# A change to a kernel

A Trainium2 kernel in raw Bass. Each change is traced through the code before it is run; then its result is given, and at the end why.

## The inputs

From the reference program:

~~~python
kernel_name = 'mk_xattn_seq_d2_seqx_r4_9bab84'
~~~

The reference program's inputs, by name, type and shape:

~~~text
x: float32 [8, 256, 256]
ctx_768: float32 [8, 77, 192]
mask_BxS2_if1: int32 [8, 77]
L0_xattn_ln1_g: float32 [4, 256]
L0_xattn_ln1_b: float32 [4, 256]
L0_xattn_w_qkv: float32 [4, 256, 3072]
L0_xattn_w_sa_o: float32 [4, 1024, 256]
L0_xattn_b_sa_o: float32 [4, 256]
L0_xattn_ln2_g: float32 [4, 256]
L0_xattn_ln2_b: float32 [4, 256]
L0_xattn_w_q: float32 [4, 256, 1024]
L0_xattn_w_kv: float32 [4, 192, 2048]
L0_xattn_w_ca_o: float32 [4, 1024, 256]
L0_xattn_b_ca_o: float32 [4, 256]
L0_xattn_ln3_g: float32 [4, 256]
L0_xattn_ln3_b: float32 [4, 256]
L0_xattn_w_ff1: float32 [4, 256, 1024]
L0_xattn_b_ff1: float32 [4, 1024]
L0_xattn_w_ff2: float32 [4, 1024, 256]
L0_xattn_b_ff2: float32 [4, 256]
L1_xattn_Wq: float32 [256, 2048]
L1_xattn_Wk: float32 [192, 2048]
L1_xattn_Wv: float32 [192, 2048]
L1_xattn_Wo: float32 [2048, 256]
L1_xattn_gamma: float32 [256]
L1_xattn_beta: float32 [256]
~~~

## The kernel

This version passes the check below. Parts that the changes do not touch are left out, as marked.

~~~python
from contextlib import ExitStack
import concourse.bass as bass
from concourse import mybir
F32 = mybir.dt.float32
F32R = mybir.dt.float32r
I32 = mybir.dt.int32
ALU = mybir.AluOpType
ACT = mybir.ActivationFunctionType
AX = mybir.AxisListType
P = 128
L = 4
B = 8
S = 256
C = 256
H = 16
D = 64
KC = 77
# ... lines 18 to 22 left out
NPAIR = H // 2
CH = 1024
# ... lines 25 to 31 stand in the diff
A_V = {0: (0, 1), 1: (1, 0), 2: (1, 1), 3: (2, None), 5: (3, None), 7: (0, 0)}
A_VNTH = {0: 1, 1: 2, 2: 3, 3: 4, 5: 6, 7: 7}
# ... lines 34 to 57 left out
QK_AT = [4 * CH, 6 * CH, 7 * CH, 3 * CH]
# ... lines 59 to 68 left out
def build(nc, x, ctx_t, mask, wts, par, rows, rows_f, out):
    with ExitStack() as ctx:
        def sb(name, shape, dt=F32):
            return ctx.enter_context(nc.sbuf_tensor(name, shape, dt))
        def sem(name):
            return ctx.enter_context(nc.semaphore(name))
        w0h, w0l = sb("w0h", [P, 8 * CH], F32R), sb("w0l", [P, 8 * CH], F32R)
        w1h, w1l = sb("w1h", [P, 8 * CH], F32R), sb("w1l", [P, 8 * CH], F32R)
        staged = sb("staged", [P, CH])
# ... lines 78 to 81 left out
        prob = sb("prob", [P, 2, 512])
        with nc.sbuf_tensor("landed", [P, 6 * CH], F32) as landed:
# ... lines 84 to 90 left out
        cTh, cTl = sb("cTh", [P, 2, CW], F32R), sb("cTl", [P, 2, CW], F32R)
# ... lines 92 to 94 left out
        pn = sb("pn", [P, 4])
# ... lines 96 to 114 left out
        def f(ap):
            return ap.bitcast(F32)
        x_in = sem("x_in")
        par_in = sem("par_in")
        pn_in = sem("pn_in")
# ... lines 120 to 124 left out
        stg_in = sem("stg_in")
        w_hi = sem("w_hi")
# ... lines 127 to 133 stand in the diff
        ln_rs = sem("ln_rs")
        ln_nm = sem("ln_nm")
# ... lines 136 to 169 left out
        b_pv = sem("b_pv")
# ... lines 171 to 177 left out
        c_gl = sem("c_gl")
        c_gh = sem("c_gh")
        c_gw = sem("c_gw")
        c_f2 = sem("c_f2")
        c_xr = sem("c_xr")
        f_ms = sem("f_ms")
        f_mb0 = sem("f_mb0")
        f_ab = sem("f_ab")
        f_ah = sem("f_ah")
        f_al = sem("f_al")
        f_sc = sem("f_sc")
        f_mb = sem("f_mb")
# ... lines 190 to 196 left out
        f_pl = sem("f_pl")
# ... lines 198 to 202 left out
        f_tl = sem("f_tl")
        f_st = sem("f_st")
# ... lines 205 to 218 stand in the diff
            pe.matmul(o, wh, ml, start=False, stop=False, skip_group_check=lint)
            return pe.matmul(o, wl, mh, start=False, stop=stop, skip_group_check=lint)
        def mm2_rest(pe, o, w, m, stop, rest):
            (wh, wl), (mh, ml) = w, m
            pe.matmul(o, wh, mh, start=False, stop=False)
            if rest == "moving":
                return pe.matmul(o, wl, mh, start=False, stop=stop)
            return pe.matmul(o, wh, ml, start=False, stop=stop)
        def cols(pair, a, b):
            return pair[0][:, a:b], pair[1][:, a:b]
        W0, W1 = (w0h, w0l), (w1h, w1l)
# ... lines 230 to 265 left out
        def ln_rstd(pool, n):
            pool.wait_ge(ln_mv, n + 1)
            pool.tensor_tensor(vare[:, :], mv[:, :, 1], eps[:, :].to_broadcast([P, 2]), ALU.add).then_inc(ln_ve, 1)
            pool.wait_ge(ln_ve, n + 1)
            pool.tensor_tensor(rstd[:, :], vare[:, :], half[:, :], ALU.pow).then_inc(ln_rs, 1)
# ... lines 271 to 297 left out
        def ln_hi(act, use, free=pj_free):
# ... lines 299 to 303 left out
        def first_dst(k):
            return cols(W0, (4 + k) * CH, (5 + k) * CH)
        def split_half(pool, reg, dst, before, i):
# ... lines 307 to 309 left out
            src = staged[:, half_ * 512:(half_ + 1) * 512]
            if isinstance(dst, int):
                hi, lo = (w[:, dst + half_ * 512:dst + half_ * 512 + 512] for w in reg)
            else:
                hi, lo = (w[:, bass.ds(dst + half_ * 512, 512)] for w in reg)
# ... lines 315 to 317 left out
            if half_:
                last.then_inc(w_lo, 1)
        def split_piece(pool, reg, dst, before, i):
            n, half_ = before + i // 4, i // 2 % 2
            src = staged[:, half_ * 512:(half_ + 1) * 512]
            if isinstance(dst, int):
                hi, lo = (w[:, dst + half_ * 512:dst + half_ * 512 + 512] for w in reg)
            else:
                hi, lo = (w[:, bass.ds(dst + half_ * 512, 512)] for w in reg)
            if i % 2 == 0:
                if half_ == 0:
                    pool.wait_ge(stg_in, (n - 2) * 16)
                pool.tensor_tensor(hi, src, ones[:, :].to_broadcast([P, 512]), ALU.mult).then_inc(w_hi, 1)
                return
            pool.wait_ge(w_hi, n * 2 + half_ + 1)
            last = pool.tensor_tensor(lo, src, f(hi), ALU.subtract)
            if half_:
                last.then_inc(w_lo, 1)
        def high_half(i):
            at = 4 * CH + i * 512
            return staged[:, i % 2 * 512:i % 2 * 512 + 512], cols(W0, at, at + 512)
        def high_hi(act, l, i):
# ... lines 340 to 342 left out
            act.activation(hi, src, ACT.Copy).then_inc(w_hi, 1)
        def high_lo(pool, l, i):
            src, (hi, lo) = high_half(i)
            pool.wait_ge(w_hi, (l * PER_LAYER + PER_LAYER) * 2 + i + 1)
# ... lines 347 to 352 stand in the diff
        def low_hi(act, l, i):
            src, (hi, lo) = low_half(i)
            if i % 2 == 0:
                act.wait_ge(stg_in, (l * PER_LAYER + NA_HIGH + i // 2 - 2) * 16)
            act.activation(hi, src, ACT.Copy).then_inc(w_hi, 1)
        def low_lo(pool, l, i):
            src, (hi, lo) = low_half(i)
            pool.wait_ge(w_hi, (l * PER_LAYER + NA_HIGH) * 2 + i + 1)
            last = pool.tensor_tensor(lo, src, f(hi), ALU.subtract)
            if i % 2:
                last.then_inc(w_lo, 1)
        def a_qk_pe(pe, i, use, ln):
            pe.wait_ge(pj_free, use - 1 + GIVEN)
            pe.wait_ge(ln_hT, ln + GIVEN)
            at = QK_AT[i // 2] + (i % 2) * 512
# ... lines 368 to 373 left out
        def a_qk_act(act, i, use):
            act.wait_ge(pj_full, use)
            act.activation(qkh[:, i % 2, 0:S], pj[:, 0:S], ACT.Copy, scale=SCALE)
            act.activation(qkh[:, i % 2, S:2 * S], pj[:, S:2 * S], ACT.Copy).then_inc(pj_hi, 1)
# ... lines 378 to 401 left out
        def a_v_act(act, v, use):
            hi, lo, src = v_parts(v)
            act.wait_ge(v_full, use)
            act.activation(hi, src, ACT.Copy).then_inc(v_hi, 1)
        def a_v_dve(dve, v, use):
            hi, lo, src = v_parts(v)
            dve.wait_ge(v_hi, use)
            dve.tensor_tensor(lo, src, f(hi), ALU.subtract).then_inc(v_free, 1)
        def a_slot_pe(pe, a, s, mode, b0=None, c1=None):
            new, old = mode != "tail", (lambda k: s - k >= 0 or mode != "first")
            at = lambda k: old(k) and (new or s - k < 0)
# ... lines 413 to 429 left out
            def turn(j, k=1):
                pe.wait_ge(a_nm, N(k, j))
                if old(k + 1):
                    pe.wait_ge(a_pl, N(k + 1, j))
                for kt in range(2):
                    for q in range(2):
                        last = pe.transpose(pt[j][:, kt * S + q * P:kt * S + (q + 1) * P],
                                            prob[:, j, q * S + kt * P:q * S + (kt + 1) * P], ident[:, :])
                last.then_inc(a_tp, 1)
# ... lines 439 to 505 left out
        def a_slot_act(act, a, s, mode, b0=None):
            new, old = mode != "tail", (lambda k: s - k >= 0 or mode != "first")
            at = lambda k: old(k) and (new or s - k < 0)
            N = lambda k, j: a.heads + (s - k) * 2 + j + 1
            def hi(j):
# ... lines 511 to 516 left out
            def halves_meet(k, j):
                act.wait_ge(a_pv, N(k, j))
                src, dst = (slice(D, P), slice(0, D)) if j == 0 else (slice(0, D), slice(D, P))
# ... lines 520 to 579 left out
        def a_slot_dve(dve, a, s, mode, b, b0=None):
            new, old = mode != "tail", (lambda k: s - k >= 0 or mode != "first")
            at = lambda k: old(k) and (new or s - k < 0)
# ... lines 583 to 878 left out
        def b_slot_act(act, a, p, mode):
# ... lines 880 to 895 left out
            if old(3) and (new or p - 3 < 0):
# ... lines 897 to 899 left out
                for j in range(2):
                    src, dst = (slice(D, P), slice(0, D)) if j == 0 else (slice(0, D), slice(D, P))
# ... lines 902 to 923 left out
        def b_slot_dve(dve, a, p, mode, b):
# ... lines 925 to 931 left out
            before = (b, p - 1) if p else (b - 1, 7)
# ... lines 933 to 965 left out
        def context_to_fixed(dve, b, free, value):
            dve.wait_ge(free, value)
            for src, dst in ((cTh, cbh), (cTl, cbl)):
                last = dve.tensor_copy(dst, f(src[:, :, b * KP:(b + 1) * KP]) if isinstance(b, int)
                                       else f(src[:, :, bass.ds(b * KP, KP)]))
            last.then_inc(ctx_b, 1)
        def b_slot_pool(pool, a, p, mode, b, l):
# ... lines 973 to 980 left out
            if old(4) and (new or p - 4 < 0):
                if old(6):
                    pool.wait_ge(b_op, N(6))
                else:
                    pool.wait_ge(a_op, a.own - 5 + p)
# ... lines 986 to 994 left out
        g_raw = [prob[:, 0, 0:S], prob[:, 0, S:2 * S], prob[:, 1, 0:S], prob[:, 1, S:2 * S]]
# ... lines 996 to 1001 stand in the diff
            def project():
                mm_, i = (m - 3) % 8, (m - 3) % 4
                pe.wait_ge(c_gw, N(3))
                if mm_ == 0 and mode != "first":
                    pe.wait_ge(c_xr, a.t)
                elif mm_ == 0:
                    pe.wait_ge(b_ot, a.own * 2)
# ... lines 1009 to 1013 left out
                last.then_inc(c_f2, 1)
# ... lines 1015 to 1019 left out
            if new:
                pe.wait_ge(ln_hT, a.lns + 1 + GIVEN)
                if old(4):
                    pe.wait_ge(c_gl, N(4))
                elif m < 2:
                    pe.wait_ge(b_ex, a.own - 1 + m)
                else:
                    pe.wait_ge(b_pl, a.own - 3 + m)
# ... lines 1028 to 1032 left out
            if b0:
                b_out_pe(pe, b0, m, "tail")
            if projects and m > 0:
# ... lines 1036 to 1048 stand in the diff
            else:
# ... lines 1050 to 1068 stand in the diff
                ln_apply(dve, following(b, mode), a.lns + 1)
            if m == 5:
                if mode == "last":
                    dve.wait_ge(pn_in, a.l * 16 + 32)
                ln_raw(dve, 0 if mode == "last" else 2, a.uses + 1)
        def c_slot_dve(dve, a, m, mode, b):
# ... lines 1075 to 1090 stand in the diff
                pool.wait_ge(ln_nm, a.lns + 1)
                add_bias(pool, b, 2)
            if m == (0 if mode == "last" else 6):
# ... lines 1094 to 1099 stand in the diff
                for p in range(0 if b else begin, 8):
                    slot(a, p, "first" if b == 0 else "last" if b == B - 1 else "steady", b)
        def batches(eng, stage, l, slot, begin=0):
            def at(b):
# ... lines 1104 to 1116 left out
        KOH, PAIRC = 312, 4 * KC
        G_COLS = HF * KOH
        VO_AT = 2 * G_COLS
# ... lines 1120 to 1146 stand in the diff
                         .rearrange("p (r c) -> p r c", r=2)).then_inc(f_ms, 16)
            with sp.Fori(0, B) as b:
                sp.wait_ge(f_y, b + 1)
                sp.dma_start(out[bass.ds(b, 1), :, :].rearrange("o (q p) c -> p (o q) c", p=P), yout[:, :, :])\
                    .then_inc(out_done, 16)
            sp.wait_ge(out_done, 16 * B + 16)
        def unit_evac_act(act, u, n, dst):
            act.wait_ge(f_ab, u + 1)
            act.activation(dst[0], f1[u % 4][:, 0:n], ACT.Copy).then_inc(f_ah, 1)
        def unit_evac_dve(dve, u, n, dst):
            dve.wait_ge(f_ah, u + 1)
            dve.tensor_tensor(dst[1], f1[u % 4][:, 0:n], f(dst[0]), ALU.subtract).then_inc(f_al, 1)
        def product_dst(u):
# ... lines 1160 to 1168 stand in the diff
        def vo_dst(i):
            return [w[0:KC, VO_AT + i * 512:VO_AT + (i + 1) * 512] for w in W0]
        def halves(eng, before, slot):
            for hb in range(2):
                before(hb)
                for k in range(4):
                    slot(4 * hb, 0, k, "first")
                with eng.Fori(1, 4) as b4:
# ... lines 1177 to 1184 stand in the diff
                for c in range(2):
                    for q in range(2):
# ... lines 1187 to 1223 stand in the diff
                        pe.wait_ge(f_tl, t + 1)
                    if old(2):
                        pe.wait_ge(f_mb, N(2))
                    q, hh, m = k % 2, k // 2, k % 2
                    for c in range(2):
                        g = [w[:, c * G_COLS + hh * 4 * KOH:c * G_COLS + (hh + 1) * 4 * KOH]
                             .rearrange("p (h n) -> p h n", h=4)[:, :, span(b4 * KP, KP)] for w in W0]
                        last = mm3(pe, sc[m][:, 0:KOH],
# ... lines 1232 to 1238 stand in the diff
                        pe.wait_ge(f_pl, N(3))
                    for h in range(4):
                        last = pe.transpose(pt[m][0:KC, h * P:(h + 1) * P],
                                            prob[:, m, h * KC:(h + 1) * KC], ident[:, :])
                    last.then_inc(f_tp, 1)
                if new:
# ... lines 1245 to 1248 left out
                    m = [[w[:, 4096 + k * 1024:4096 + (k + 1) * 1024].rearrange("p (h e c) -> p h e c", h=2, e=2)
                          [:, :, e, :] for w in W1] for e in range(2)]
# ... lines 1251 to 1257 stand in the diff
                    pe.wait_ge(fv_al, t * 4 - (4 if k < 2 else 0) + 2 * hh + 2)
                    if kk == 0 and (mode != "first" or t):
# ... lines 1260 to 1267 left out
                if new and k == 2:
                    pe.wait_ge(f_tl, t + 1)
                    turn(t + 1)
            halves(pe, before, slot)
        def final_act(act):
# ... lines 1273 to 1290 stand in the diff
            def slot(t, b4, k, mode):
                new, old = mode != "tail", (lambda j: k - j >= 0 or mode != "first")
                N = lambda j: t * 4 + (k - j) + 1
                if old(1) and (new or k < 1):
                    m = (k - 1) % 2
                    act.wait_ge(f_tp, N(1))
                    if old(3):
                        act.wait_ge(f_op, N(3))
                    act.activation(pth[0:KC, m, :], pt[m][0:KC, :], ACT.Copy).then_inc(f_ph, 1)
                if not new:
                    return
                if k == 3:
                    act.wait_ge(f_sc, N(0))
                    x_hi(t + 1)
                m = k % 2
                act.wait_ge(f_nb, N(0))
                for h in range(4):
                    v = prob[:, m, h * KC:(h + 1) * KC]
                    last = act.activation(v, v, ACT.Exp, bias=nbias[:, m, h:h + 1], scale=SCALE_F,
                                          accum_out=psums[:, m, h:h + 1])
                last.then_inc(f_ex, 1)
                act.wait_ge(fv_ab, N(0))
                if mode != "first" or t:
                    act.wait_ge(f_op, t * 4 - (2 if k < 2 else 0))
                act.activation(vo_dst(k)[0], pv[k % 2][0:KC, :], ACT.Copy).then_inc(fv_ah, 1)
            halves(act, before, slot)
        def final_dve(dve):
            def x_copy(t):
                dve.tensor_copy(norm[:, :, :], xs(t)).then_inc(f_xc, 1)
            def x_lo(t):
# ... lines 1321 to 1335 stand in the diff
            dve.wait_ge(f_ms, 32)
# ... lines 1337 to 1344 stand in the diff
                N = lambda j: t * 4 + (k - j) + 1
                if old(1) and (new or k < 1):
# ... lines 1347 to 1350 left out
                    hi, lo = vo_dst((k - 1) % 4)
# ... lines 1352 to 1358 stand in the diff
                    m = k % 2
# ... lines 1360 to 1364 left out
                    dve.tensor_tensor(v, sc[m][:, 0:KOH].rearrange("p (h k) -> p h k", h=4)[:, :, 0:KC],
                                      bias, ALU.add).then_inc(f_mb, 1)
                    dve.wait_ge(f_mb, N(0))
# ... lines 1368 to 1375 left out
                if old(1) and (new or k < 1):
                    m = (k - 1) % 2
                    dve.wait_ge(f_ph, N(1))
                    dve.tensor_tensor(ptl[0:KC, m, :], pt[m][0:KC, :], f(pth[0:KC, m, :]), ALU.subtract)\
                        .then_inc(f_pl, 1)
# ... lines 1381 to 1385 left out
                if k == 2 and mode != "first":
# ... lines 1387 to 1392 left out
                    dve.memset(pace[:, :], 0.0)
# ... lines 1394 to 1407 stand in the diff
                                                        GB[:, 1, :], ALU.mult, ALU.add)
                    last.then_inc(f_y, 1)
            halves(dve, before, slot)
        def final_pool(pool):
            def slot(t, b4, k, mode):
                new, old = mode != "tail", (lambda j: k - j >= 0 or mode != "first")
                if old(1) and (new or k < 1):
                    m = (k - 1) % 2
                    v = prob[:, m, 0:PAIRC].rearrange("p (h k) -> p h k", h=4)
                    pool.wait_ge(f_rc, t * 4 + k)
# ... lines 1418 to 1425 stand in the diff
            sp.sem_inc(out_done, 16)
            xin = x.rearrange("b (q p) c -> p b q c", p=P)
            sp.dma_start(xres[:, 0:1, :, :], xin[:, 0:1, :, :]).then_inc(x_in, 16)
            sp.dma_start(staged[:, :], wts[0, :, :]).then_inc(stg_in, 16)
            sp.dma_start(landed[:, 4 * CH:5 * CH], wts[1, :, :]).then_inc(first_in[0], 16)
            for e, raw in enumerate((ctx_raw0, ctx_raw1)):
                sp.dma_start(raw, ctx_t[e, :, :]).then_inc(ctx_in, 16)
            sp.dma_start(landed[:, 5 * CH:6 * CH], wts[2, :, :]).then_inc(first_in[1], 16)
            sp.dma_start(landed[:, 3 * CH:4 * CH], wts[3, :, :]).then_inc(first_in[2], 16)
            sp.dma_start(xres[:, 1:2, :, :], xin[:, 1:2, :, :]).then_inc(x_next, 16)
            sp.wait_ge(w_lo, 1)
            sp.dma_start(staged[:, :], wts[NA_HIGH, :, :]).then_inc(stg_in, 16)
            sp.dma_start(xres[:, 2:B, :, :], xin[:, 2:B, :, :]).then_inc(x_rest, 16)
            def stage(a, b):
                with sp.Fori(a, b) as k:
                    sp.wait_ge(w_lo, k)
                    sp.dma_start(staged[:, :], wts[bass.ds(k, 1), :, :].rearrange("o p n -> p (o n)"))\
                        .then_inc(stg_in, 16)
            for l in range(L):
                base = l * PER_LAYER + NA_HIGH
                stage(base + 1, base + 13)
                for b in range(B):
                    for p in range(NPAIR):
                        k_fetch(sp, l, b, p)
                        if b % 2 and p == 6:
# ... lines 1451 to 1456 stand in the diff
        def _(pe):
            pe.wait_ge(setup_g, 2)
            ln_turn(pe, 1, 0, vb, v_full, v_free)
            pe.wait_ge(w_lo, 1)
            a_qk_pe(pe, 0, 1, 1)
            pe.wait_ge(w_lo, 2)
            a_v_pe(pe, A_V[7], 2, 1)
            for l in range(L):
# ... lines 1465 to 1472 left out
                a, c0 = At(pe, l, B, 1), At(pe, l, 0, 2)
                pe.wait_ge(w_lo, l * PER_LAYER + NA_HIGH + NA_LOW + NB + NC)
# ... lines 1475 to 1479 left out
                if l + 1 < L:
                    pe.wait_ge(w_lo, (l + 1) * PER_LAYER + NA_HIGH)
                    a_qk_pe(pe, 0, a.uses + 1, a.lns + 1)
                c_slot_pe(pe, a, 1, "tail")
                if l + 1 < L:
# ... lines 1485 to 1491 stand in the diff
            def params(l):
                act.dma_start(pk[:, :], par[l, :, 4:20])\
# ... lines 1494 to 1497 left out
            act.dma_start(pn[:, :], par[0, :, 0:4]).then_inc(pn_in, 16)
# ... lines 1499 to 1501 left out
            for k in (1, 2, 3):
                act.wait_ge(first_in[k - 1], 16)
                if k == 1:
                    act.wait_ge(w_hi, 2)
                act.activation(first_dst(k)[0], landing[(None, 6, 7, 0)[k]], ACT.Copy).then_inc(w_hi, 2)
            a_qk_act(act, 0, 1)
            a_v_act(act, A_V[7], 2)
            act.wait_ge(setup_g, 4)
            act.activation(cTh[64:P, 1, :], f(cTl[64:P, 1, :]), ACT.Copy).then_inc(setup_g, 1)
            for l in range(L):
                if l:
                    act.wait_ge(xb, 24 * l)
# ... lines 1514 to 1520 stand in the diff
                a, c0 = At(act, l, B, 1), At(act, l, 0, 2)
                for m in range(3):
                    b_slot_act(act, a, m, "tail")
                    c_slot_act(act, c0, m, "first")
                b_batches(act, 2, l, lambda a, m, mode, b: c_slot_act(act, a, m, mode), 3)
                act.activation(warm[:, :], eps[:, :], ACT.Exp)
                if l + 1 < L:
# ... lines 1528 to 1534 stand in the diff
            dve.sem_inc(pj_free, GIVEN)
# ... lines 1536 to 1545 left out
            hi, lo = first_dst(0)
            dve.tensor_copy(hi, staged[:, :]).then_inc(w_hi, 2)
            ln_apply(dve, 0, 0)
            dve.wait_ge(w_hi, 2)
            dve.tensor_tensor(lo, staged[:, :], f(hi), ALU.subtract).then_inc(w_lo, 1)
            dve.wait_ge(pn_in, 16)
            ln_raw(dve, 0, 1, vb, v_full, v_hi, v_free)
            ln_lo(dve, 0)
            dve.wait_ge(w_hi, 4)
            dve.tensor_tensor(first_dst(1)[1], landing[6], f(first_dst(1)[0]), ALU.subtract).then_inc(w_lo, 1)
            a_qk_dve(dve, 0, 1)
            for l in range(L):
                batches(dve, 0, l, lambda a, s, mode, b: a_slot_dve(dve, a, s, mode, b))
                a, b0 = At(dve, l, B, 0), At(dve, l, 0, 1)
                a_slot_dve(dve, a, 0, "tail", B, b0)
                for p in (1, 2):
                    b_slot_dve(dve, b0, p, "first", 0)
                a_slot_dve(dve, a, 2, "tail", B)
                b_batches(dve, 1, l, lambda a, p, mode, b: b_slot_dve(dve, a, p, mode, b), 3)
# ... lines 1565 to 1572 stand in the diff
                b_slot_dve(dve, a, 5, "tail", B)
                b_batches(dve, 2, l, lambda a, m, mode, b: c_slot_dve(dve, a, m, mode, b), 5)
                a = At(dve, l, B, 2)
                if l + 1 < L:
# ... lines 1577 to 1583 stand in the diff
            pool.memset(ident[:, :], 0.0).then_inc(setup_g, 1)
# ... lines 1585 to 1593 left out
            for e, raw in enumerate((ctx_raw0, ctx_raw1)):
                last = pool.tensor_tensor(cTl[:, e, :], raw, f(cTh[:, e, :]), ALU.subtract)
            last.then_inc(setup_g, 1)
            pool.wait_ge(w_lo, 2)
            for k in (2, 3):
                pool.wait_ge(w_hi, 2 * k + 2)
                hi, lo = first_dst(k)
                pool.tensor_tensor(lo, landing[(None, 6, 7, 0)[k]], f(hi), ALU.subtract).then_inc(w_lo, 1)
            for l in range(L):
                batches(pool, 0, l, lambda a, s, mode, b: a_slot_pool(pool, a, s, mode, b, l))
                a, b0 = At(pool, l, B, 0), At(pool, l, 0, 1)
                a_slot_pool(pool, a, 0, "tail", B, l)
                b_batches(pool, 1, l, lambda a, p, mode, b: b_slot_pool(pool, a, p, mode, b, l), 0)
                a, c0 = At(pool, l, B, 1), At(pool, l, 0, 2)
                for m in range(4):
                    b_slot_pool(pool, a, m, "tail", B, l)
                    for i in ((), (0,), (1, 2), (3,))[m]:
                        c_rest_pool(pool, c0, i)
# ... lines 1612 to 1618 stand in the diff
    def tiles(w, n):
# ... lines 1620 to 1661 left out
def kernel(**inputs):
# ... lines 1663 to 1673 left out
    par = np.concatenate([column(n(m)) for i in (1, 2, 3) for m in (f"ln{i}_g", f"ln{i}_b")]
                         + [column(n("b_ff1"))], axis=2)
    par = np.concatenate([par, par[:1]])
# ... lines 1677 to 1689 left out
~~~

## The check

Each version is built for the chip and then run in the instruction-level simulator with its race detector on. The run must end, and the outputs must be finite and agree with the reference within bounds. A version can fail by a data race, a semaphore race, a deadlock, NaN or inf, wrong values, a read of memory that it has not written, or a refusal by the build. The simulator fills memory that was never written with NaN and refuses most reads of bytes that still belong to an earlier tile.

## Change 1, to the kernel above

~~~diff
--- before.py
+++ after.py
@@ -25,7 +25,7 @@
 NA_LOW, NB, NC, NA_HIGH = 4, 8, 4, 4
 PER_LAYER = NA_LOW + NB + NC + NA_HIGH
 NSTREAM = NA_HIGH + L * PER_LAYER
-NCHUNK = NSTREAM + 12
+K_HALVES = (2, 3, 4, 5)
 CW = B * KP
 QK_USES = NPAIR * B
 LAYER_USES = 2 * QK_USES + B
@@ -127,7 +127,11 @@
         w_lo = sem("w_lo")
         setup_g = sem("setup_g")
         setup_v = sem("setup_v")
-        met = sem("met")
+        k_hi = sem("k_hi")
+        k_lo = sem("k_lo")
+        f_wh = sem("f_wh")
+        f_wl = sem("f_wl")
+        f_wo = sem("f_wo")
         ln_st = sem("ln_st")
         ln_mv = sem("ln_mv")
         ln_ve = sem("ln_ve")
@@ -205,14 +209,11 @@
         f_xn = sem("f_xn")
         f_y = sem("f_y")
         out_done = sem("out_done")
-        f_in = [sem(f"f_in{i}") for i in range(8)]
+        f_in = [sem(f"f_in{i}") for i in range(12)]
         fv_ab = sem("fv_ab")
         fv_ah = sem("fv_ah")
         fv_al = sem("fv_al")
         GIVEN = 1
-        def barrier(eng, k):
-            eng.drain().then_inc(met, 1)
-            eng.wait_ge(met, 4 * k)
         def mm3(pe, o, w, m, start, stop, lint=False):
             (wh, wl), (mh, ml) = w, m
             pe.matmul(o, wh, mh, start=start, stop=False, skip_group_check=lint)
@@ -347,6 +348,19 @@
             last = pool.tensor_tensor(lo, src, f(hi), ALU.subtract)
             if i % 2:
                 last.then_inc(w_lo, 1)
+        def wk_half(i):
+            at = i % 2 * 512
+            to = 4096 + i * 512
+            return landing[i // 2][:, at:at + 512], cols(W1, to, to + 512)
+        def wk_hi(act, i):
+            src, (hi, lo) = wk_half(i)
+            if i % 2 == 0:
+                act.wait_ge(f_in[i // 2], 16)
+            act.activation(hi, src, ACT.Copy).then_inc(k_hi, 1)
+        def wk_lo(pool, i):
+            src, (hi, lo) = wk_half(i)
+            pool.wait_ge(k_hi, i + 1)
+            pool.tensor_tensor(lo, src, f(hi), ALU.subtract).then_inc(k_lo, 1)
         def low_half(i):
             at = LOW_ORDER[i // 2] * CH + i % 2 * 512
             return staged[:, i % 2 * 512:i % 2 * 512 + 512], cols(W0, at, at + 512)
@@ -996,6 +1010,8 @@
         g_hi = [pth[:, i // 2, (i % 2) * S:(i % 2 + 1) * S] for i in range(4)]
         g_lo = [ptl[:, i // 2, (i % 2) * S:(i % 2 + 1) * S] for i in range(4)]
         f1 = [sc[0], sc[1], pt[0], pt[1]]
+        def c_ends(a, mode):
+            return a.l == L - 1 and mode == "last"
         def c_slot_pe(pe, a, m, mode, b0=None):
             new, old = mode != "tail", (lambda k: m - k >= 0 or mode != "first")
             N = lambda k: a.pairs + (m - k) + 1
@@ -1036,13 +1052,13 @@
                 project()
             if b0:
                 b_proj_pe(pe, b0, m, "tail")
-            if new and m == 4:
+            if new and m == 4 and not c_ends(a, mode):
                 ln_turn(pe, a.uses + 1, a.lns + 1)
         def c_slot_act(act, a, m, mode):
             new = mode != "tail"
             N = lambda k: a.pairs + (m - k) + 1
             act.wait_ge(c_f1, N(0))
-            if m == 7:
+            if m == 7 and not c_ends(a, mode):
                 ln_hi(act, a.uses + 1)
             if m >= 4 or mode != "first":
                 act.wait_ge(c_gw, N(4))
@@ -1050,19 +1066,21 @@
                 act.wait_ge(b_tp, a.own - 1 + m // 2)
             act.activation(g_raw[m % 4], f1[m % 4][:, 0:S], ACT.Gelu, bias=pk[:, 8 + m:9 + m])\
                 .then_inc(c_gl, 1)
+            if m >= 4 or mode != "first":
+                act.wait_ge(c_f2, N(4))
+            else:
+                act.wait_ge(b_pv, a.own - 1 + m // 2)
+            act.wait_ge(c_gl, N(0))
+            act.activation(g_hi[m % 4], g_raw[m % 4], ACT.Copy).then_inc(c_gh, 1)
             if new and m == (0 if mode == "last" else 6):
                 high_hi(act, a.l, a.b)
             if mode == "last" and a.l + 1 < L and m in (5, 6):
                 low_hi(act, a.l + 1, m - 5)
-        def c_copy_dve(dve, a, m, mode):
-            N = lambda k: a.pairs + (m - k) + 1
-            dve.wait_ge(c_gl, N(0))
-            if m >= 4 or mode != "first":
-                dve.wait_ge(c_f2, N(4))
-            else:
-                dve.wait_ge(b_pv, a.own - 1 + m // 2)
-            dve.tensor_copy(g_hi[m % 4], g_raw[m % 4]).then_inc(c_gh, 1)
+            if new and a.l == L - 1 and m == 4 and a.b in K_HALVES:
+                wk_hi(act, K_HALVES.index(a.b))
         def c_norm_dve(dve, a, m, mode, b):
+            if c_ends(a, mode):
+                return
             if m == 1:
                 ln_stats(dve, following(b, mode), a.lns + 1)
             if m == 3:
@@ -1075,16 +1093,15 @@
             if m == 3 and mode != "first":
                 residual(dve, c_f2, a.pairs, c_xr, b - 1, a.biases, pv[0])
             if mode != "tail":
-                if m == 7:
+                if m == 7 and not c_ends(a, mode):
                     ln_lo(dve, a.lns + 1)
-                c_copy_dve(dve, a, m, mode)
                 c_norm_dve(dve, a, m, mode, b)
         def c_rest_pool(pool, a, m):
             N = lambda k: a.pairs + (m - k) + 1
             pool.wait_ge(c_gh, N(0))
             pool.tensor_tensor(g_lo[m % 4], g_raw[m % 4], f(g_hi[m % 4]), ALU.subtract).then_inc(c_gw, 1)
         def c_slot_pool(pool, a, m, mode, b):
-            if m == 2:
+            if m == 2 and not c_ends(a, mode):
                 ln_rstd(pool, a.lns + 1)
             c_rest_pool(pool, a, m)
             if m == 5:
@@ -1094,6 +1111,8 @@
                 high_lo(pool, a.l, b)
             if mode == "last" and a.l + 1 < L and m >= 6:
                 low_lo(pool, a.l + 1, m - 6)
+            if a.l == L - 1 and m == 4 and b in K_HALVES:
+                wk_lo(pool, K_HALVES.index(b))
         def b_batches(eng, stage, l, slot, begin):
             for b in range(B):
                 a = At(eng, l, b, stage)
@@ -1120,27 +1139,26 @@
         MB = brow[:, :, :].rearrange("p m n -> p (m n)")[:, 0:B * KC]
         GB = xres[:, B, :, :]
         yout = otr
-        landing = [landed[:, 3 * CH:4 * CH], staged[:, :], prob[:, :, :].rearrange("p m n -> p (m n)"),
-                   *(landed[:, i * CH:(i + 1) * CH] for i in (0, 1, 2, 4, 5))]
-        NLAND = len(landing)
-        FINAL_ORDER = ([("w", 0), ("w", 1), ("u", 0), ("u", 1), ("w", 2), ("u", 2), ("u", 3), ("w", 3), ("u", 4),
-                        ("u", 5), ("w", 4), ("w", 5), ("u", 6), ("u", 7), ("w", 6), ("w", 7), ("u", 8), ("u", 9),
-                        ("w", 8), ("w", 9), ("u", 10), ("u", 11), ("w", 10), ("w", 11)]
-                       + [("u", u) for u in range(12, 16)])
+        lands = [landed[:, k * CH:(k + 1) * CH] for k in range(6)]
+        landing = [lands[3], lands[2], lands[0], lands[1], staged[:, :], lands[3], lands[2],
+                   prob[:, :, :].rearrange("p m n -> p (m n)"), lands[4], lands[5], lands[0], lands[1]]
+        FINAL_ORDER = [("w", 2), ("u", 0), ("u", 1), ("w", 3), ("u", 2), ("w", 4), ("u", 3), ("w", 5), ("u", 4),
+                       ("u", 5), ("w", 6), ("u", 6), ("w", 7), ("u", 7), ("w", 8), ("u", 8), ("w", 9), ("u", 9),
+                       ("w", 10), ("u", 10), ("w", 11), ("u", 11), ("u", 12), ("u", 13), ("u", 14), ("u", 15)]
         def span(a, n):
             return slice(a, a + n) if isinstance(a, int) else bass.ds(a, n)
+        def wk_sync(sp):
+            sp.wait_ge(b_pv, L * QK_USES)
+            for i in range(4):
+                sp.dma_start(landing[i], wts[NSTREAM + i, :, :]).then_inc(f_in[i], 16)
         def final_sync(sp):
-            for i in range(12):
-                if i == 0:
-                    sp.wait_ge(b_pv, L * QK_USES)
-                if i == 1:
-                    sp.wait_ge(w_lo, NSTREAM)
-                if i == 2:
-                    sp.wait_ge(met, 4)
-                if i >= NLAND:
-                    sp.wait_ge(w_lo, NSTREAM + i - NLAND + 1)
-                sp.dma_start(landing[i % NLAND], wts[NSTREAM + i, :, :]).then_inc(f_in[i % NLAND], 16)
-            sp.wait_ge(w_lo, NSTREAM + 10)
+            free = {4: (w_lo, NSTREAM), 5: (k_lo, 2), 6: (k_lo, 4), 7: (c_gw, L * QK_USES), 8: (c_f2, L * QK_USES),
+                    10: (f_wl, 1), 11: (f_wl, 2)}
+            for i in range(4, 12):
+                if i in free:
+                    sp.wait_ge(*free[i])
+                sp.dma_start(landing[i], wts[NSTREAM + i, :, :]).then_inc(f_in[i], 16)
+            sp.wait_ge(f_wl, 3)
             sp.dma_start(staged[:, 0:B * KC].bitcast(I32), mask.rearrange("b k -> (b k)").partition_broadcast(P))\
                 .then_inc(f_ms, 16)
             sp.dma_start(GB, rows_f.rearrange("r c -> (r c)").partition_broadcast(P)
@@ -1160,9 +1178,13 @@
             base = 4096 * (u // 8) + (u % 8) * 512
             return cols(W1, base, base + 512)
         def chunk_dst(i):
+            if i < 4:
+                return cols(W1, 4096 + i * CH, 4096 + (i + 1) * CH)
             j = (i - 4) // 2
-            at = i * CH if i < 4 else (j * CH if i % 2 == 0 else 4096 + j * CH)
+            at = j * CH if i % 2 == 0 else 4096 + j * CH
             return cols(W0, at, at + CH)
+        def by_pool(i):
+            return i >= 4 and i % 2 == 1
         def g_dst(i):
             h, c = i // 2, i % 2
             return cols(W0, c * G_COLS + h * KOH, c * G_COLS + (h + 1) * KOH)
@@ -1177,8 +1199,8 @@
                     t = eng.snap(b4 + hb * 4)
                     for k in range(4):
                         slot(t, b4, k, "steady")
-                for k in range(4):
-                    slot(4 * hb + 4, 4, k, "tail")
+            for k in range(4):
+                slot(8, 4, k, "tail")
         def final_pe(pe):
             def turn(t):
                 pe.wait_ge(f_xc, t + 1)
@@ -1187,37 +1209,62 @@
                         last = pe.transpose(pj[:, c * S + q * P:c * S + (q + 1) * P],
                                             norm[:, q, c * P:(c + 1) * P], ident[:, :])
                 last.then_inc(f_tt, 1)
-            turn(0)
+            own = [what[1] for what in FINAL_ORDER if what[0] == "w" and not by_pool(what[1])]
             for u in range(16):
                 h, second = u % 8, u // 8
-                pe.wait_ge(w_lo, NSTREAM + (4 + 2 * (h // 2) + 2 if second else h // 2 + 1))
+                if u == 0:
+                    pe.wait_ge(w_lo, NSTREAM)
+                    pe.wait_ge(c_gl, L * QK_USES)
+                    pe.wait_ge(c_xr, L * B)
+                if second:
+                    pe.wait_ge(f_wl, own.index(4 + 2 * (h // 2)) + 1)
+                    pe.wait_ge(f_wo, h // 2 + 1)
+                elif h < 4:
+                    pe.wait_ge(k_lo, 2 * (h // 2) + 2)
+                else:
+                    pe.wait_ge(f_wl, own.index(h // 2) + 1)
                 if u >= 4:
                     pe.wait_ge(f_al, u - 3)
                 for e in range(2):
                     for dc in range(2):
                         w = h * 512 + dc * 256
-                        last = mm3(pe, f1[u % 4][:, e * 256:(e + 1) * 256],
-                                   cols(W0, w + e * P, w + (e + 1) * P), cols(W0, 4096 + w, 4096 + w + 256),
-                                   dc == 0, dc == 1)
+                        first = cols(W0, w + e * P, w + (e + 1) * P) if second \
+                            else cols(W1, 4096 + w + e * P, 4096 + w + (e + 1) * P)
+                        last = mm3(pe, f1[u % 4][:, e * 256:(e + 1) * 256], first,
+                                   cols(W0, 4096 + w, 4096 + w + 256), dc == 0, dc == 1)
+                last.then_inc(f_ab, 1)
+                if u == 11:
+                    turn(0)
+            def g_unit(hb, i):
+                u = 16 + 16 * hb + i
+                h, c = i // 2, i % 2
+                if hb and i < 4:
+                    pe.wait_ge(*((f_mb, 16), (f_mb, 16), (f_pl, 15), (f_pl, 16))[i])
+                else:
+                    pe.wait_ge(f_al, u - 3)
+                w, k = h * 512 + c * P, slice(hb * KOH, (hb + 1) * KOH)
+                mm3(pe, f1[u % 4][:, 0:KOH], cols(W1, w, w + P), (cTh[:, 0, k], cTl[:, 0, k]), True, False)
+                last = mm2_rest(pe, f1[u % 4][:, 0:KOH], cols(W1, w + 256, w + 256 + P), (cTh[:, 1, k], None),
+                                True, "moving")
                 last.then_inc(f_ab, 1)
             def before(hb):
-                if hb:
-                    pe.wait_ge(f_mb, 16)
-                    pe.wait_ge(f_pl, 16)
-                for i in range(16):
-                    u = 16 + 16 * hb + i
-                    h, c = i // 2, i % 2
-                    pe.wait_ge(f_al, u - 3)
-                    if u == 16:
-                        pe.wait_ge(f_al, 16)
-                    w, k = h * 512 + c * P, slice(hb * KOH, (hb + 1) * KOH)
-                    mm3(pe, f1[u % 4][:, 0:KOH], cols(W1, w, w + P), (cTh[:, 0, k], cTl[:, 0, k]), True, False)
-                    last = mm2_rest(pe, f1[u % 4][:, 0:KOH], cols(W1, w + 256, w + 256 + P), (cTh[:, 1, k], None),
-                                    True, "moving")
-                    last.then_inc(f_ab, 1)
+                if hb == 0:
+                    for i in range(16):
+                        g_unit(0, i)
+                else:
+                    slot(4, 4, 0, "turn")
+                    for i in (0, 1):
+                        g_unit(1, i)
+                    slot(4, 4, 0, "out")
+                    for i in (2, 3):
+                        g_unit(1, i)
+                    slot(4, 4, 1, "out")
+                    for i in range(4, 16):
+                        g_unit(1, i)
                 pe.wait_ge(f_al, 32 + 16 * hb)
             def slot(t, b4, k, mode):
-                new, old = mode != "tail", (lambda j: k - j >= 0 or mode != "first")
+                new = mode in ("first", "steady")
+                old = lambda j: k - j >= 0 or mode != "first"
                 N = lambda j: t * 4 + (k - j) + 1
                 if new:
                     if k == 0:
@@ -1232,7 +1279,7 @@
                                    (hTh[:, c, q * P:(q + 1) * P], hTl[:, c, q * P:(q + 1) * P]), g,
                                    c == 0, c == 1)
                     last.then_inc(f_sc, 1)
-                if old(1) and (new or k < 1):
+                if old(1) and (new or k < 1) and mode != "out":
                     m = (k - 1) % 2
                     pe.wait_ge(f_nm, N(1))
                     if old(3):
@@ -1251,7 +1298,7 @@
                     mm3(pe, pv[k % 2][0:KC, :], (cbh[:, 0, 0:KC], cbl[:, 0, 0:KC]), m[0], True, False)
                     last = mm2_rest(pe, pv[k % 2][0:KC, :], (cbh[:, 1, 0:KC], None), m[1], True, "stationary")
                     last.then_inc(fv_ab, 1)
-                if old(2) and (new or k < 2):
+                if old(2) and (new or k < 2) and mode != "turn":
                     kk = (k - 2) % 4
                     q, hh, m = kk % 2, kk // 2, kk % 2
                     pe.wait_ge(f_pl, N(2))
@@ -1273,18 +1320,21 @@
             def x_hi(t):
                 act.wait_ge(f_tt, t + 1)
                 act.activation(hTh[:, :, :], pj[:, :].rearrange("p (c n) -> p c n", c=2), ACT.Copy).then_inc(f_th, 1)
-            x_hi(0)
             for what, i in FINAL_ORDER:
                 if what == "u":
                     unit_evac_act(act, i, 512, product_dst(i))
+                    if i == 11:
+                        x_hi(0)
                     continue
-                act.wait_ge(f_in[i % NLAND], 16 * (i // NLAND + 1))
+                act.wait_ge(f_in[i], 16)
                 if i >= 4:
-                    act.wait_ge(f_ab, 2 * ((i - 4) // 2) + 2)
-                act.activation(chunk_dst(i)[0], landing[i % NLAND], ACT.Copy).then_inc(w_hi, 2)
+                    act.wait_ge(f_ab, 2 * ((i - 4) // 2) + 2 if by_pool(i) else 1)
+                act.activation(chunk_dst(i)[0], landing[i], ACT.Copy).then_inc(f_wh, 1)
             def before(hb):
-                act.wait_ge(f_ab, 16)
-                if hb:
+                if hb == 0:
+                    act.wait_ge(f_ab, 16)
+                else:
+                    slot(4, 4, 0, "tail")
                     act.wait_ge(f_sc, 16)
                 for i in range(16):
                     unit_evac_act(act, 16 + 16 * hb + i, KOH, g_dst(i))
@@ -1321,15 +1371,21 @@
                 dve.wait_ge(f_th, t + 1)
                 dve.tensor_tensor(hTl[:, :, :], pj[:, :].rearrange("p (c n) -> p c n", c=2), f(hTh[:, :, :]),
                                   ALU.subtract).then_inc(f_tl, 1)
-            x_copy(0)
-            x_lo(0)
+            n = 0
             for what, i in FINAL_ORDER:
                 if what == "u":
                     unit_evac_dve(dve, i, 512, product_dst(i))
+                    if i == 8:
+                        x_copy(0)
+                    if i == 11:
+                        x_lo(0)
+                    continue
+                n += 1
+                if by_pool(i):
                     continue
                 hi, lo = chunk_dst(i)
-                dve.wait_ge(w_hi, 2 * (NSTREAM + i + 1))
-                dve.tensor_tensor(lo, landing[i % NLAND], f(hi), ALU.subtract).then_inc(w_lo, 1)
+                dve.wait_ge(f_wh, n)
+                dve.tensor_tensor(lo, landing[i], f(hi), ALU.subtract).then_inc(f_wl, 1)
             zeros = prob[:, :, :].rearrange("p m n -> p (m n)")[:, 0:B * KC]
             dve.memset(MB, float("-inf")).then_inc(f_mb0, 1)
             dve.memset(zeros, 0.0).then_inc(f_mb0, 1)
@@ -1337,8 +1393,12 @@
             dve.wait_ge(f_mb0, 2)
             dve.copy_predicated(MB, staged[:, 0:B * KC].bitcast(I32), zeros).then_inc(f_mb0, 1)
             def before(hb):
+                if hb:
+                    slot(4, 4, 0, "tail")
                 for i in range(16):
                     unit_evac_dve(dve, 16 + 16 * hb + i, KOH, g_dst(i))
+                    if hb and i in (3, 7):
+                        slot(4, 4, 2 if i == 3 else 3, "tail")
                 dve.wait_ge(f_mb0, 3)
             def slot(t, b4, k, mode):
                 new, old = mode != "tail", (lambda j: k - j >= 0 or mode != "first")
@@ -1352,7 +1412,7 @@
                     dve.tensor_tensor(lo, pv[m][0:KC, :], f(hi), ALU.subtract).then_inc(fv_al, 1)
                 if new and k == 0:
                     if mode == "first" and t == 0:
-                        context_to_fixed(dve, t, w_lo, NCHUNK)
+                        context_to_fixed(dve, t, f_wl, 6)
                     else:
                         context_to_fixed(dve, t, fv_al, t * 4)
                 if new:
@@ -1394,14 +1454,14 @@
                     for q in range(2):
                         last = dve.bn_aggr(mv[:, q, :], stats[:, q, :])
                     last.then_inc(ln_mv, 1)
-                    dve.wait_ge(ln_mv, t + 24 * L + 1)
+                    dve.wait_ge(ln_mv, t + 24 * L)
                     dve.wait_ge(out_done, t * 16)
                     for q in range(2):
                         last = dve.scalar_tensor_tensor(yout[:, q, :], xs(t - 1)[:, q, :], mv[:, q, 0:1],
                                                         GB[:, 0, :], ALU.subtract, ALU.mult)
                     last.then_inc(f_xn, 1)
                 if k == 3 and mode != "first":
-                    dve.wait_ge(ln_rs, t + 24 * L + 1)
+                    dve.wait_ge(ln_rs, t + 24 * L)
                     dve.wait_ge(f_xn, t)
                     for q in range(2):
                         last = dve.scalar_tensor_tensor(yout[:, q, :], yout[:, q, :], rstd[:, q:q + 1],
@@ -1418,8 +1478,19 @@
                     pool.tensor_tensor(v, v, rsum[:, m, :].unsqueeze(2).to_broadcast([P, 4, KC]), ALU.mult)\
                         .then_inc(f_nm, 1)
                 if k == 3 and mode != "first":
-                    ln_rstd(pool, t + 24 * L)
-            halves(pool, lambda hb: None, slot)
+                    ln_rstd(pool, t + 24 * L - 1)
+            n = 0
+            for what, i in FINAL_ORDER:
+                n += what == "w"
+                if what == "w" and by_pool(i):
+                    hi, lo = chunk_dst(i)
+                    pool.wait_ge(f_wh, n)
+                    pool.tensor_tensor(lo, landing[i], f(hi), ALU.subtract).then_inc(f_wo, 1)
+            def before(hb):
+                if hb:
+                    for k in range(4):
+                        slot(4, 4, k, "tail")
+            halves(pool, before, slot)
         block = ctx.enter_context(nc.Block())
         @block.sync
         def _(sp):
@@ -1451,6 +1522,8 @@
                             k = base + 13 + b // 2
                             sp.wait_ge(w_lo, k)
                             sp.dma_start(staged[:, :], wts[k, :, :]).then_inc(stg_in, 16)
+                if l + 1 == L:
+                    wk_sync(sp)
                 stage(base + 17, min(base + 21, NSTREAM))
             final_sync(sp)
         @block.tensor
@@ -1485,7 +1558,6 @@
                     a_v_pe(pe, A_V[7], a.vuses, a.lns + 1)
                 else:
                     c_slot_pe(pe, a, 2, "tail")
-            barrier(pe, 1)
             final_pe(pe)
         @block.scalar
         def _(act):
@@ -1514,7 +1586,8 @@
                     act.wait_ge(c_gl, l * QK_USES)
                 params(l)
                 batches(act, 0, l, lambda a, s, mode, b: a_slot_act(act, a, s, mode))
-                act.dma_start(pn[:, :], par[l + 1, :, 0:4]).then_inc(pn_in, 16)
+                if l + 1 < L:
+                    act.dma_start(pn[:, :], par[l + 1, :, 0:4]).then_inc(pn_in, 16)
                 a, b0 = At(act, l, B, 0), At(act, l, 0, 1)
                 a_slot_act(act, a, 0, "tail", b0)
                 b_batches(act, 1, l, lambda a, p, mode, b: b_slot_act(act, a, p, mode), 1)
@@ -1528,7 +1601,6 @@
                     a = At(act, l, B, 2)
                     a_qk_act(act, 0, a.uses + 1)
                     a_v_act(act, A_V[7], a.vuses)
-            barrier(act, 1)
             final_act(act)
         @block.vector
         def _(dve):
@@ -1565,8 +1637,6 @@
                 a, c0 = At(dve, l, B, 1), At(dve, l, 0, 2)
                 for m in range(3):
                     b_slot_dve(dve, a, m, "tail", B)
-                    for i in ((), (0,), (1, 2))[m]:
-                        c_copy_dve(dve, c0, i, "first")
                     c_norm_dve(dve, c0, m, "first", 0)
                 for m in (3, 4):
                     c_slot_dve(dve, c0, m, "first", 0)
@@ -1577,7 +1647,6 @@
                     a_qk_dve(dve, 0, a.uses + 1)
                 else:
                     c_slot_dve(dve, a, 3, "tail", B)
-            barrier(dve, 1)
             final_dve(dve)
         @block.gpsimd
         def _(pool):
@@ -1612,7 +1681,6 @@
                     if m == 2:
                         ln_rstd(pool, c0.lns + 1)
                 b_batches(pool, 2, l, lambda a, m, mode, b: c_slot_pool(pool, a, m, mode, b), 4)
-            barrier(pool, 1)
             final_pool(pool)
 def _chunks(v):
     import numpy as np
~~~

### Trace

1. Hunks in order.
- Constants: `NCHUNK` goes, `K_HALVES = (2, 3, 4, 5)` comes.
- Semaphores: `met` goes; `k_hi`, `k_lo`, `f_wh`, `f_wl`, `f_wo` come; `f_in` grows from 8 to 12; `barrier` goes.
- `wk_half`, `wk_hi`, `wk_lo`: `landing[0..1]` into W1 columns 4096 to 6144.
- `c_ends` guards the last LN; `g_hi` copy moves from DVE to ACT; wk calls at m == 4.
- `landing` becomes a 12-entry list; `FINAL_ORDER`, `wk_sync`, `final_sync` rewritten.
- `chunk_dst`, `by_pool`, `halves`, `final_pe` units, f1 banks, `slot(4, 4, ...)` tails.
- `final_act`, `final_dve`, `final_pool`: new counts, LN offset down by one.
- Call sites: `wk_sync`, no barriers, `pn` DMA guarded, early `c_copy_dve` calls removed.

2. LN count. `c_ends` is true for l = 3, mode "last", and skips statistics, `ln_rstd`, `ln_turn`, `ln_hi` and `ln_lo` for that batch. The final LN waits move from `t + 24 * L + 1` to `t + 24 * L`, and `ln_rstd(pool, t + 24 * L - 1)` waits `ln_mv` at t + 24 * L. One fewer everywhere; this agrees.

3. Weight counts. The w entries are 2 to 11, ten of them. `by_pool` takes 5, 7, 9, 11, so `f_wo` ends at 4 and PE asks at most h // 2 + 1 = 4. The rest, 2, 3, 4, 6, 8, 10, give `f_wl` = 6, which is what `context_to_fixed(dve, t, f_wl, 6)` asks. `n` on DVE and Pool counts all w entries, as `f_wh` does. For u = 8, `own.index(4) + 1` = 3; for u = 14, `own.index(10) + 1` = 6. For h = 4, `own.index(2) + 1` = 1. These close.

4. Landing reuse inside the final stage. Entries 0 and 5 share lands[3]: DMA 5 waits `(k_lo, 2)`, which follows both halves of chunk 0. Entries 1 and 6 share lands[2]: `(k_lo, 4)`. Entries 2 and 10 share lands[0]: `(f_wl, 1)`, the low part of chunk 2. Entries 3 and 11: `(f_wl, 2)`, chunk 3. The mask into `staged` waits `f_wl` 3, chunk 4. Each low subtract follows its high copy through `f_wh` or `k_hi`, so both readers are done. `f_in` has one semaphore for each DMA and every wait is 16. Closed for the final stage.

5. The wk stage. For i = 0, b = 2: ACT waits `f_in[0]` 16, copies lands[3] columns 0 to 511 to W1[4096:4608], and increments `k_hi`. Pool at b = 2 waits `k_hi` 1. The last is i = 3, b = 5, W1[5632:6144], `k_lo` 4. `chunk_dst` puts chunks 0 and 1 at the same columns, and PE reads `4096 + w` with a wait on `2 * (h // 2) + 2`. What else holds W1 there in stage C is in lines left out, so this is not judged.

6. GELU copy on ACT. `act.wait_ge(c_gl, N(0))` stands between the write of `g_raw` and its read, and `c_f2` or `b_pv` guards the old `g_hi`. The Pool subtract waits `c_gh`. The early ACT calls for m = 0, 1, 2 already exist in `for m in range(3)`, so removing the early DVE calls loses no increment.

7. Who else uses `landing`? The list was indexed by number in other places, and renumbering must suit them. The old list was 0: landed 3, 1: staged, 2: prob, 3: landed 0, 4: landed 1, 5: landed 2, 6: landed 4, 7: landed 5. The new list is 0: lands[3], 1: lands[2], 2: lands[0], 3: lands[1], 4: staged, 5: lands[3], 6: lands[2], 7: prob, 8: lands[4], 9: lands[5], 10: lands[0], 11: lands[1].
The start-up ACT code, outside every hunk, is `act.activation(first_dst(k)[0], landing[(None, 6, 7, 0)[k]], ACT.Copy)` for k = 1, 2, 3. DVE has `dve.tensor_tensor(first_dst(1)[1], landing[6], ...)`, and Pool has `landing[(None, 6, 7, 0)[k]]` for k = 2, 3.

8. Does the start-up DMA follow the new numbers? The sync lines are also outside the hunks: `landed[:, 4 * CH:5 * CH]` from `wts[1]` with `first_in[0]`, `landed[:, 5 * CH:6 * CH]` from `wts[2]` with `first_in[1]`, `landed[:, 3 * CH:4 * CH]` from `wts[3]` with `first_in[2]`. In the old list 6, 7, 0 are landed 4, 5, 3: an exact match. In the new list:
- k = 1 waits `first_in[0]` and reads lands[2], columns 2048 to 3071, while the data sits in columns 4096 to 5119.
- k = 2 waits `first_in[1]` and reads `prob`, while the data sits in columns 5120 to 6143.
- k = 3 reads lands[3], correct.

9. Could other writers fill those bytes first? Printed DMAs before `wk_sync` write `landed` only in blocks 3, 4 and 5. The context goes to `ctx_raw0` and `ctx_raw1`, whose place is left out; each holds CW = 8 * 78 = 624 columns (KOH = 312 = 4 * 78). Even if they lay in block 2, one would not fill 1024 columns, and their semaphore is `ctx_in`, which this loop does not wait on. Both together (1248) do not fit one block. `prob` is written in the attention slots. Their work on ACT and Pool follows this start-up code in program order, and no printed line before the loop writes `prob` by name. So at least part of the copied block is memory that no printed line has written, NaN in the simulator.

10. Is the source looked up early, before the new list exists? No: `landing` is a variable of `build`, its only printed binding precedes `nc.Block()`, and the engine functions read it when called. A different binding for the start-up would have to be in left-out lines, but the exact match of 6, 7, 0 with the old order speaks for one list.

11. Consequence. `first_dst(1)` is W0[5 * CH:6 * CH], `first_dst(2)` is W0[6 * CH:7 * CH]. `QK_AT` contains 6 * CH, so the first layer's q and k products use the bad chunk, and `a_v_pe` uses its neighbours. `pool.tensor_tensor(lo, landing[7] ...)` carries the same bytes. The fault is met in the first instructions of ACT, long before the final stage. A clash with a later `prob` writer could also be seen as a race, and so could an alias of block 2, but the read of unwritten bytes needs no particular schedule.

12. Weighing. The final-stage counts and landing reuse close. The renumbered `landing` list with the untouched 6 and 7 at start-up does not close: ACT copies lands[2], where nothing shown has been written, and `prob`, on every schedule. The forecast is a failure by a read of never-written memory; NaN in the products is the next form it could take, and a race report the third.

Verdict before the run: it reads memory that it has not written, or goes out of bounds (chance of passing: 4 in 100).

### Result

The version read memory that it had not written, or went out of bounds.

~~~text
RuntimeError: Attempt to read data for sbuf tensor landed (id: 16) accessed memory that's uninitialized
~~~

## Trying a fix

Step 8 found it: the message's "sbuf tensor landed", "uninitialized", is lands[2], read at k = 1 through index 6 before any printed write. The start-up lookups on ACT, DVE and Pool must name blocks 4, 5 and 3 again, which are now entries 8, 9 and 0.

~~~diff
--- before.py
+++ after.py
@@ -1576,5 +1576,5 @@
                 if k == 1:
                     act.wait_ge(w_hi, 2)
-                act.activation(first_dst(k)[0], landing[(None, 6, 7, 0)[k]], ACT.Copy).then_inc(w_hi, 2)
+                act.activation(first_dst(k)[0], landing[(None, 8, 9, 0)[k]], ACT.Copy).then_inc(w_hi, 2)
             a_qk_act(act, 0, 1)
             a_v_act(act, A_V[7], 2)
@@ -1625,5 +1625,5 @@
             ln_lo(dve, 0)
             dve.wait_ge(w_hi, 4)
-            dve.tensor_tensor(first_dst(1)[1], landing[6], f(first_dst(1)[0]), ALU.subtract).then_inc(w_lo, 1)
+            dve.tensor_tensor(first_dst(1)[1], landing[8], f(first_dst(1)[0]), ALU.subtract).then_inc(w_lo, 1)
             a_qk_dve(dve, 0, 1)
             for l in range(L):
@@ -1668,5 +1668,5 @@
                 pool.wait_ge(w_hi, 2 * k + 2)
                 hi, lo = first_dst(k)
-                pool.tensor_tensor(lo, landing[(None, 6, 7, 0)[k]], f(hi), ALU.subtract).then_inc(w_lo, 1)
+                pool.tensor_tensor(lo, landing[(None, 8, 9, 0)[k]], f(hi), ALU.subtract).then_inc(w_lo, 1)
             for l in range(L):
                 batches(pool, 0, l, lambda a, s, mode, b: a_slot_pool(pool, a, s, mode, b, l))
~~~

Entries 8, 9 and 0 are landed blocks 4, 5 and 3, the blocks that `first_in[0]` to `first_in[2]` announce, so all three engines read landed data as before the change. No count or space moves. The remaining risk is a race that the early stop hid: W1 or the low landed blocks may still be in use when `wk_sync` and `wk_hi` write them, and the lines that would show it are left out. The final-stage counts close, so a pass is likelier. Chance of passing: 82 in 100.

The patched version passed the check.

The run confirms that restoring the three start-up lookups ends the failure; the simulator passed it, and the patched version was not run on a chip. The patch cures the fault and gives up neither order, overlap nor any part of the change. No other numeric lookup of the old list stands in the printed lines. The three edits were run together, so none is proven alone.

## Why change 1 failed

The rule is that copies and subtracts such as these may read only bytes that have been written, and a wait for the full count of a DMA's semaphore shows that DMA's own destination written; it makes no unwritten bytes readable. The first half comes from the stated check. The second rests on the page "DMA: Bandwidth & Descriptors" of the Trainium skill, by which the full count of a DMA's semaphore says that this DMA's data has landed. Before the change the waits on `first_in` protected these lines, because the numbers in the list named the blocks that the three DMAs fill.

By the code a chip would be harmed (not run): leftover bytes would enter `first_dst(1)` as weights in place of `wts[1]`, and `prob` contents would enter `first_dst(2)`.

The trace in hindsight. Steps 7 and 8 decided it, by setting the untouched indices against both lists and the DMA targets. Step 9 leaned on left-out lines for the places of `ctx_raw0` and `ctx_raw1`. Its size argument leaves a gap, because two buffers of 624 columns could straddle and cover a 1024-column block; the run settles that the block held unwritten bytes. Step 11's remark on `a_v_pe` also rests on left-out lines. The read of `prob` at k = 2 was never reached as a message of its own, and the patched version reads `lands[5]` there. The pass also settles, for the simulator only, step 5's open doubt about W1 and the counts of steps 2 to 4.

To carry over. When a change reorders a list of buffers, look up every index into it, outside the hunks too, and compare the buffer each now gives with the bytes that the waits before the access show to be written.
